# A change to a kernel

A Trainium2 kernel in Tile. Each change is traced through the code before it is run; then its result is given, and at the end why.

## The inputs

From the reference program:

~~~python
kernel_name = 'mk_seq_postln_d1_jaxref_r4_233e1b'
_drawn_inputs = setup_inputs
def setup_inputs(seed: int=0):
    np.random.seed(seed)
    _w = jnp.asarray
    def _L0_attn_setup():
        import jax, jax.numpy as jnp
        import numpy as np
        D_MODEL = 512
        HEADS = 16
        HEAD_DIM = D_MODEL // HEADS
        key = jax.random.key(seed)
        k1, k2, k3 = jax.random.split(key, 3)
        B, S = (1, 512)
        x = jax.random.normal(k1, (B, S, D_MODEL), dtype=jnp.float32)
        Wqkv_w = jax.random.normal(k2, (D_MODEL + 2 * HEAD_DIM, D_MODEL), dtype=jnp.float32) * D_MODEL ** (-0.5)
        Wqkv_b = jnp.zeros((D_MODEL + 2 * HEAD_DIM,), dtype=jnp.float32)
        out_w = jax.random.normal(k3, (D_MODEL, D_MODEL), dtype=jnp.float32) * D_MODEL ** (-0.5)
        out_b = jnp.zeros((D_MODEL,), dtype=jnp.float32)
        return {'x': x, 'Wqkv_w': Wqkv_w, 'Wqkv_b': Wqkv_b, 'out_w': out_w, 'out_b': out_b}
    _L0_attn_in = _L0_attn_setup()
    def _L0_ffn_setup():
        import jax, jax.numpy as jnp
        import numpy as np
        B, S, D, E, FF, TOPK = (4, 512, 512, 8, 128, 2)
        key = jax.random.key(seed)
        k0, k1, k2, k3, k4 = jax.random.split(key, 5)
        x = jax.random.normal(k0, (B, S, D), dtype=jnp.float32)
        router_w = jax.random.normal(k1, (E, D), dtype=jnp.float32) * 0.02
        w1 = jax.random.normal(k2, (E, D, FF), dtype=jnp.float32) * 0.02
        w2 = jax.random.normal(k3, (E, FF, D), dtype=jnp.float32) * 0.02
        w3 = jax.random.normal(k4, (E, D, FF), dtype=jnp.float32) * 0.02
        return {'x': x, 'router_w': router_w, 'w1': w1, 'w2': w2, 'w3': w3}
    _L0_ffn_in = _L0_ffn_setup()
    _d = {'L0_attn_x': _L0_attn_in['x'], 'L0_attn_Wqkv_w': _L0_attn_in['Wqkv_w'], 'L0_attn_Wqkv_b': _L0_attn_in['Wqkv_b'], 'L0_attn_out_w': _L0_attn_in['out_w'], 'L0_attn_out_b': _L0_attn_in['out_b'], 'L0_ffn_router_w': _L0_ffn_in['router_w'], 'L0_ffn_w1': _L0_ffn_in['w1'], 'L0_ffn_w2': _L0_ffn_in['w2'], 'L0_ffn_w3': _L0_ffn_in['w3']}
    _x0 = _d['L0_attn_x']
    _d['L0_attn_x'] = jax.random.normal(jax.random.fold_in(jax.random.key(seed), 1), (2, 2048, 512), dtype=_x0.dtype)
    del _x0
    return _d
def setup_inputs(seed=0):
    import zlib
    import numpy as np
    out = dict(_drawn_inputs(seed))
    spreads = {'L0_attn_Wqkv_b': (0.0, 0.1), 'L0_attn_out_b': (0.0, 0.1)}
    factors = {'L0_ffn_router_w': 3.723, 'L0_ffn_w1': 3.29, 'L0_ffn_w2': 3.215, 'L0_ffn_w3': 3.214}
    for name, (base, spread) in spreads.items():
        noise = np.random.default_rng([zlib.crc32(name.encode()), seed]).standard_normal(out[name].shape)
        drawn = base * np.exp(spread * noise) if base else spread * noise
        out[name] = jnp.asarray(drawn.astype(out[name].dtype))
    for name, factor in factors.items():
        out[name] = (out[name] * factor).astype(out[name].dtype)
    return out
~~~

## The kernel

This version passes the check below.

~~~python
import math
from collections import deque
from contextlib import ExitStack
import concourse.bass as bass
import concourse.tile as tile
from concourse import mybir
from concourse._compat import with_exitstack
from concourse.masks import make_identity
F32 = mybir.dt.float32
BF16 = mybir.dt.bfloat16
U32 = mybir.dt.uint32
I32 = mybir.dt.int32
AF = mybir.ActivationFunctionType
ALU = mybir.AluOpType
AX = mybir.AxisListType
PSUM = bass.MemoryType.PSUM
P = 128
HD = 32
NG = 4
TG = 4
GT = TG * P
MASKED = -1.0e30
EPS = 1e-5
LIMIT = 1.0e20
@with_exitstack
def mqa_postln_moe_postln(
    ctx: ExitStack,
    tc: tile.TileContext,
    x: bass.AP,
    wqkv: bass.AP,
    bqkv: bass.AP,
    wout: bass.AP,
    bout: bass.AP,
    wrouter: bass.AP,
    w1: bass.AP,
    w2: bass.AP,
    w3: bass.AP,
    out: bass.AP,
):
    nc = tc.nc
    B, S, D = x.shape
    E, _, FF = w1.shape
    NHH = D // P
    NDC = D // P
    GPB = S // GT
    NGRP = B * GPB
    NT = NGRP * TG
    TPB = GPB * TG
    EB = 4
    scale = 1.0 / math.sqrt(HD)
    const = ctx.enter_context(tc.tile_pool(name="const", bufs=1))
    wts = ctx.enter_context(tc.tile_pool(name="wts", bufs=1))
    def quad(g):
        return slice(g * HD, (g + 1) * HD)
    def mm(*args, **kwargs):
        return tc.keep_in_program_order(nc.tensor.matmul(*args, **kwargs))
    def tr(*args):
        return tc.keep_in_program_order(nc.tensor.transpose(*args))
    ident = const.tile([P, P], F32, name="ident")
    make_identity(nc, ident)
    ident_b = const.tile([P, P], BF16, name="ident_b")
    nc.vector.tensor_copy(ident_b, ident)
    ones = const.tile([P, HD], F32, name="ones")
    nc.vector.memset(ones, 1.0)
    mask_qk = const.tile([P, NHH, P], BF16, name="mask_qk")
    mask_kq = const.tile([P, NHH, P], BF16, name="mask_kq")
    for m, step, ch in ((mask_qk, -1, 1), (mask_kq, 1, -1)):
        nc.gpsimd.memset(m, 0.0)
        nc.gpsimd.affine_select(
            out=m, in_=m, compare_op=ALU.is_ge, fill=MASKED, base=0,
            pattern=[[0, NHH], [step, P]], channel_multiplier=ch,
        )
    neg = const.tile([P, P], BF16, name="neg")
    nc.vector.memset(neg, 0.0)
    for g in range(NG):
        nc.vector.memset(neg[g * HD : g * HD + 2, :], -1.0)
    shifts = []
    for i in range(2):
        sh = const.tile([P, NHH, NG, HD], BF16, name=f"shift{i}")
        nc.vector.memset(sh, 0.0)
        shifts.append(sh)
    iota_e = const.tile([P, TG, E], F32, name="iota_e")
    nc.gpsimd.iota(
        iota_e, pattern=[[0, TG], [1, E]], base=0, channel_multiplier=0,
        allow_small_or_imprecise_dtypes=True,
    )
    neg_half = const.tile([P, TG], F32, name="neg_half")
    nc.vector.memset(neg_half, -0.5)
    fine = const.tile([P, NT, D // HD], F32, name="fine")
    bq_sb = const.tile([P, NHH], F32, name="bq_sb")
    bkv_sb = const.tile([P, 1], F32, name="bkv_sb")
    bo_sb = const.tile([P, D], F32, name="bo_sb")
    wqT = wts.tile([P, NDC, D], F32, name="wqT")
    wkvT = wts.tile([P, NDC, NG, HD], F32, name="wkvT")
    woT = wts.tile([P, NHH, D], F32, name="woT")
    wrT = wts.tile([P, NDC, E], F32, name="wrT")
    w1_sb = wts.tile([P, NDC, E, FF], BF16, name="w1_sb")
    w3_sb = wts.tile([P, NDC, E, FF], BF16, name="w3_sb")
    w2_sb = wts.tile([P, E, D], BF16, name="w2_sb")
    def run(full):
        es = ExitStack()
        kvp = es.enter_context(tc.tile_pool(name="kv", bufs=GPB + 1))
        grp = es.enter_context(tc.tile_pool(name="grp", bufs=2))
        x1p = es.enter_context(tc.tile_pool(name="x1p", bufs=3))
        att = es.enter_context(tc.tile_pool(name="att", bufs=2))
        ptp = es.enter_context(tc.tile_pool(name="pt", bufs=3))
        ffn = es.enter_context(tc.tile_pool(name="ffn", bufs=2))
        sml = es.enter_context(tc.tile_pool(name="sml", bufs=4))
        psc = es.enter_context(tc.tile_pool(name="psc", bufs=2, space=PSUM))
        psa = es.enter_context(tc.tile_pool(name="psa", bufs=1, space=PSUM))
        psm = es.enter_context(tc.tile_pool(name="psm", bufs=3, space=PSUM))
        def pair():
            return psc.tile([P, 2, NHH, P], F32, tag="sc", name="sc")
        def bank(dtype=F32, shape=(P, 512)):
            return psm.tile(list(shape), dtype, tag="m", name="m")
        def load_x(G):
            b, gi = divmod(G, GPB)
            xt = grp.tile([P, TG, D], F32, tag="x", name="xt")
            nc.sync.dma_start(
                xt, x[b, gi * GT : (gi + 1) * GT, :].rearrange("(t p) d -> p t d", p=P)
            )
            return xt
        def prep_weights():
            wq_n = grp.tile([P, NHH, D], F32, tag="qT", name="wq_n")
            wkv_n = ffn.tile([2 * HD, D], F32, tag="a", name="wkv_n")
            wo_n = grp.tile([P, NHH, D], F32, tag="qT", name="wo_n")
            wr_n = ffn.tile([E, D], F32, tag="a", name="wr_n")
            nc.scalar.dma_start(wkv_n, wqkv[D:, :])
            nc.scalar.dma_start(wq_n, wqkv[:D, :].rearrange("(h p) d -> p h d", p=P))
            with nc.allow_non_contiguous_dma(reason="a few hundred bias elements"):
                nc.scalar.dma_start(bq_sb, bqkv[:D].rearrange("(h p) -> p h", p=P))
                for g in range(NG):
                    lo = D + (HD if g == NG - 1 else 0)
                    nc.scalar.dma_start(
                        bkv_sb[quad(g), :], bqkv[lo : lo + HD].rearrange("(p o) -> p o", o=1)
                    )
            nc.scalar.dma_start(bo_sb, bout.partition_broadcast(P))
            nc.scalar.dma_start(wo_n, wout.rearrange("(h p) d -> p h d", p=P))
            nc.scalar.dma_start(wr_n, wrouter)
            for dc in range(NDC):
                dcs = slice(dc * P, (dc + 1) * P)
                t = bank()
                tr(t[:, : 2 * HD], wkv_n[:, dcs], ident[: 2 * HD, : 2 * HD])
                nc.vector.tensor_copy(
                    wkvT[:, dc, : NG - 1, :],
                    t[:, None, :HD].to_broadcast([P, NG - 1, HD]),
                )
                nc.vector.tensor_copy(wkvT[:, dc, NG - 1, :], t[:, HD : 2 * HD])
            for dst, src in ((wqT, wq_n), (woT, wo_n)):
                for dc in range(NDC):
                    t = bank()
                    for hh in range(NHH):
                        tr(
                            t[:, hh * P : (hh + 1) * P],
                            src[:, hh, dc * P : (dc + 1) * P], ident,
                        )
                    nc.vector.tensor_copy(dst[:, dc, :], t)
            t = bank()
            for dc in range(NDC):
                tr(t[:, dc * E : (dc + 1) * E], wr_n[:, dc * P : (dc + 1) * P], ident[:E, :E])
            nc.vector.tensor_copy(wrT, t[:, : NDC * E].rearrange("p (c e) -> p c e", c=NDC))
        def load_experts():
            for w_sb, w in ((w1_sb, w1), (w3_sb, w3)):
                for dc in range(NDC):
                    nc.gpsimd.dma_start(
                        w_sb[:, dc, :, :],
                        w[:, dc * P : (dc + 1) * P, :].rearrange("e p f -> p e f"),
                    )
            nc.gpsimd.dma_start(w2_sb, w2.rearrange("e p d -> p e d"))
        kT, v, qTs = {}, {}, {}
        def project(G, xt):
            st = {}
            def turn(t):
                if t == 0:
                    st["xT"] = grp.tile([P, NDC, GT], F32, tag="xT", name="xT", bufs=1)
                p_t = bank()
                for dc in range(NDC):
                    tr(p_t[:, dc * P : (dc + 1) * P], xt[:, t, dc * P : (dc + 1) * P], ident)
                nc.scalar.copy(
                    st["xT"][:, :, t * P : (t + 1) * P],
                    p_t.rearrange("p (c k) -> p c k", c=NDC),
                )
                nc.gpsimd.tensor_add(xt[:, t, :], xt[:, t, :], bo_sb)
            def keys():
                kT_g = kvp.tile([P, GT], F32, tag="kT", name="kT_g")
                v_g = kvp.tile([P, TG, HD], F32, tag="v", name="v_g")
                kT[G], v[G] = kT_g, v_g
                p_kv = bank()
                for dc in range(NDC):
                    mm(
                        p_kv, wkvT[:, dc, :, :].rearrange("p g d -> p (g d)"), st["xT"][:, dc, :],
                        start=(dc == 0), stop=(dc == NDC - 1),
                    )
                last = quad(NG - 1)
                vT = grp.tile([P, GT], F32, tag="vT", name="vT", bufs=1)
                nc.scalar.activation(
                    kT_g[: last.start, :], p_kv[: last.start, :], AF.Identity,
                    bias=bkv_sb[: last.start, :],
                )
                nc.scalar.activation(
                    vT[last, :], p_kv[last, :], AF.Identity, bias=bkv_sb[last, :]
                )
                nc.vector.tensor_scalar(
                    kT_g[last, :], p_kv[:HD, :], bkv_sb[:HD, :], None, ALU.add
                )
                st["vT"] = vT
            def values():
                last = quad(NG - 1)
                p_v = bank()
                for t in range(TG):
                    tr(
                        p_v[:, t * HD : (t + 1) * HD], st["vT"][last, t * P : (t + 1) * P],
                        ident[last, last],
                    )
                nc.vector.tensor_copy(
                    v[G], p_v[:, : TG * HD].rearrange("p (t d) -> p t d", t=TG)
                )
            def queries(hh):
                if hh == 0:
                    qTs[G] = grp.tile([P, TG, NHH, P], F32, tag="qT", name="qT")
                p_q = bank()
                for dc in range(NDC):
                    mm(
                        p_q, wqT[:, dc, hh * P : (hh + 1) * P], st["xT"][:, dc, :],
                        start=(dc == 0), stop=(dc == NDC - 1),
                    )
                nc.scalar.activation(
                    qTs[G][:, :, hh, :], p_q.rearrange("p (t k) -> p t k", t=TG),
                    AF.Identity, bias=bq_sb[:, hh : hh + 1],
                )
            items = [(0.5, lambda t=t: turn(t)) for t in range(TG)]
            items += [(3.4, keys)]
            items += [(3.4, lambda hh=hh: queries(hh)) for hh in range(NHH)]
            items += [(0.4, values)]
            return items
        def shift_steps(T):
            G, t = divmod(T, TG)
            b, gi = divmod(G, GPB)
            qT = qTs[G]
            n = 1 + (gi + t if full else 0)
            st = {}
            def first():
                st["pmax"] = att.tile([P, NHH, NG, GPB - 1 + TG], F32, tag="pmax", name="pmax")
            def tile_max(kt, i):
                ps = [pair() for _ in range(2)]
                diag = kt == t
                if diag:
                    for g in range(NG):
                        mm(ps[g // 2][:, g % 2, :, :], ident_b, mask_qk, start=True, stop=False)
                for hh in range(NHH):
                    for g in range(NG):
                        mm(
                            ps[g // 2][:, g % 2, hh, :], qT[quad(g), t, hh, :],
                            kT[G][quad(g), kt * P : (kt + 1) * P],
                            start=not diag, stop=not diag or hh == NHH - 1,
                        )
                for g2 in range(2):
                    nc.vector.tensor_reduce(
                        st["pmax"][:, :, 2 * g2 : 2 * g2 + 2, i].rearrange("p h g -> p g h"),
                        ps[g2], AX.X, ALU.max,
                    )
            def group_max(c, hh, i):
                ps = [pair() for _ in range(2)]
                for g in range(NG):
                    mm(
                        ps[g // 2][:, g % 2, :, :].rearrange("p h k -> p (h k)"),
                        qT[quad(g), t, hh, :], kT[b * GPB + c][quad(g), :],
                        start=True, stop=True,
                    )
                for g2 in range(2):
                    nc.vector.tensor_reduce(
                        st["pmax"][:, hh, 2 * g2 : 2 * g2 + 2, i],
                        ps[g2].rearrange("p g h k -> p g (h k)"), AX.X, ALU.max,
                    )
            def parts():
                mx = sml.tile([P, NHH, NG], F32, tag="mx", name="mx")
                nc.vector.tensor_reduce(mx, st["pmax"][:, :, :, :n], AX.X, ALU.max)
                sh = shifts[T % 2]
                nc.vector.tensor_copy(sh[:, :, :, 0], mx)
                nc.vector.tensor_sub(sh[:, :, :, 1], mx, sh[:, :, :, 0])
            def turned():
                sh = shifts[T % 2]
                p_t = bank(BF16, (P, NHH, P))
                for hh in range(NHH):
                    tr(p_t[:, hh, :], sh[:, hh, :, :].rearrange("p g d -> p (g d)"), ident_b)
                shT = att.tile([P, NHH, P], BF16, tag="shT", name="shT")
                nc.vector.tensor_copy(shT, p_t)
                shTs[T] = shT
            steps = [first, lambda: tile_max(t, 0)]
            if full:
                steps += [lambda kt=kt: tile_max(kt, 1 + kt) for kt in range(t)]
                steps += [
                    lambda c=c, hh=hh: group_max(c, hh, 1 + t + c)
                    for c in range(gi) for hh in range(NHH)
                ]
            return steps + [parts], turned
        shTs = {}
        def moments(y, mv):
            s = sml.tile([P, 6], F32, tag="st", name="st")
            nc.vector.bn_stats(s, y)
            nc.vector.bn_aggr(mv, s)
        def normalize(o, y, mv):
            r = sml.tile([P, 2], F32, tag="r", name="r")
            nc.vector.tensor_scalar(r[:, 1:2], mv[:, 1:2], EPS, None, ALU.add)
            nc.gpsimd.tensor_tensor(r[:, 0:1], r[:, 1:2], neg_half[:, 0:1], ALU.pow)
            nc.vector.tensor_scalar(r[:, 1:2], mv[:, 0:1], r[:, 0:1], -1.0, ALU.mult, ALU.mult)
            nc.scalar.activation(o, y, AF.Identity, bias=r[:, 1:2], scale=r[:, 0:1])
        x1s = {}
        def after(T, acc, c_sb, xt):
            G, t = divmod(T, TG)
            st = {}
            def sums():
                p_l = bank(F32, (P, NHH, P))
                for g in range(NG):
                    mm(p_l[quad(g), :, :], ones, acc[:, g, :, :], start=True, stop=True)
                lT = att.tile([P, D // HD, HD], F32, tag="lT", name="lT", bufs=1)
                nc.vector.transpose(
                    lT.rearrange("p a b -> p (a b)"), p_l.rearrange("p h k -> p (h k)")
                )
                nc.vector.tensor_scalar(fine[:, T, :], lT[:, :, 0], LIMIT, None, ALU.is_le)
                rl = sml.tile([P, D // HD], F32, tag="rl", name="rl")
                nc.vector.reciprocal(rl, lT[:, :, 0])
                nc.vector.tensor_copy(lT, rl[:, :, None].to_broadcast([P, D // HD, HD]))
                rT = att.tile([P, D], F32, tag="rT", name="rT", bufs=1)
                nc.vector.transpose(rT, lT.rearrange("p a b -> p (a b)"))
                ctxT = att.tile([P, NHH, P], F32, tag="ctxT", name="ctxT", bufs=1)
                nc.vector.tensor_mul(ctxT.rearrange("p h k -> p (h k)"), c_sb, rT)
                st["ctxT"] = ctxT
            def project_out():
                p_o = bank()
                for hh in range(NHH):
                    mm(
                        p_o, st["ctxT"][:, hh, :], woT[:, hh, :],
                        start=(hh == 0), stop=(hh == NHH - 1),
                    )
                if t == 0:
                    x1s[G] = x1p.tile([P, TG, D], F32, tag="x1", name="x1")
                y = x1s[G][:, t, :]
                nc.vector.tensor_add(y, p_o, xt[:, t, :])
                mv = sml.tile([P, 2], F32, tag="mv", name="mv")
                moments(y, mv)
                normalize(y, y, mv)
            return [(0.9, sums), (3.4, project_out)]
        def experts(G):
            b, gi = divmod(G, GPB)
            x1 = x1s[G]
            st = {}
            def route(t):
                if t == 0:
                    st["x1b"] = ffn.tile([P, NDC, GT], BF16, tag="x1b", name="x1b", bufs=1)
                    st["top"] = sml.tile([P, TG, 8], F32, tag="top", name="top")
                    st["idx"] = sml.tile([P, TG, 8], U32, tag="idx", name="idx")
                p_t = bank()
                for dc in range(NDC):
                    tr(p_t[:, dc * P : (dc + 1) * P], x1[:, t, dc * P : (dc + 1) * P], ident)
                x1T = ffn.tile([P, NDC, P], F32, tag="x1T", name="x1T")
                nc.scalar.copy(x1T, p_t.rearrange("p (c k) -> p c k", c=NDC))
                nc.gpsimd.tensor_copy(st["x1b"][:, :, t * P : (t + 1) * P], x1T)
                st["x1T", t] = x1T
            def score(t):
                p_r = bank()
                for dc in range(NDC):
                    mm(
                        p_r[:, :E], st["x1T", t][:, dc, :], wrT[:, dc, :],
                        start=(dc == 0), stop=(dc == NDC - 1),
                    )
                sc = sml.tile([P, E], F32, tag="sc", name="sc")
                nc.vector.tensor_copy(sc, p_r[:, :E])
                nc.vector.max(st["top"][:, t, :], sc)
                nc.vector.max_index(st["idx"][:, t, :], st["top"][:, t, :], sc)
                if t == TG - 1:
                    gates()
            def gates():
                top, idx = st["top"], st["idx"]
                w = sml.tile([P, 2, TG], F32, tag="w", name="w")
                den = sml.tile([P, TG], F32, tag="den", name="den")
                nc.vector.tensor_sub(den, top[:, :, 1], top[:, :, 0])
                nc.scalar.activation(w[:, 1, :], den, AF.Exp)
                nc.vector.tensor_scalar(den, w[:, 1, :], 1.0, 2.0, ALU.add, ALU.mult)
                nc.vector.reciprocal(w[:, 0, :], den)
                nc.vector.tensor_mul(w[:, 1, :], w[:, 1, :], w[:, 0, :])
                idf = sml.tile([P, TG, 2], F32, tag="idf", name="idf")
                nc.vector.tensor_copy(idf, idx[:, :, :2])
                gs = []
                for i in range(2):
                    gt = sml.tile([P, TG, E], F32, tag=f"gate{i}", name="gt")
                    nc.vector.tensor_tensor(
                        gt, iota_e, idf[:, :, i : i + 1].to_broadcast([P, TG, E]), ALU.is_equal
                    )
                    nc.vector.tensor_mul(gt, gt, w[:, i, :, None].to_broadcast([P, TG, E]))
                    gs.append(gt)
                nc.vector.tensor_add(gs[0], gs[0], gs[1])
                st["gate"] = gs[0]
            def up(t, j):
                if j == 0:
                    st["h", t] = ffn.tile([P, E, FF], BF16, tag="h", name="h", bufs=1)
                es_ = slice(j * EB, (j + 1) * EB)
                p1, p3 = bank(), bank()
                for p_h, w_sb in ((p1, w1_sb), (p3, w3_sb)):
                    for dc in range(NDC):
                        mm(
                            p_h, st["x1b"][:, dc, t * P : (t + 1) * P],
                            w_sb[:, dc, es_, :].rearrange("p e f -> p (e f)"),
                            start=(dc == 0), stop=(dc == NDC - 1),
                        )
                a = ffn.tile([P, EB, FF], F32, tag="a", name="a")
                af = a.rearrange("p e f -> p (e f)")
                nc.scalar.activation(af, p1, AF.Tanh, scale=0.5)
                nc.vector.scalar_tensor_tensor(af, af, 1.0, p1, ALU.add, ALU.mult)
                nc.gpsimd.tensor_mul(
                    a, a, st["gate"][:, t, es_, None].to_broadcast([P, EB, FF])
                )
                nc.vector.tensor_mul(
                    st["h", t][:, es_, :].rearrange("p e f -> p (e f)"), p3, af
                )
            def turn(t):
                p_t = bank(BF16, (P, E, P))
                for e in range(E):
                    tr(p_t[:, e, :], st["h", t][:, e, :], ident_b)
                hT = ffn.tile([P, E, P], BF16, tag="hT", name="hT")
                nc.scalar.copy(hT, p_t)
                st["hT", t] = hT
            def down(t):
                p_y = bank()
                for e in range(E):
                    mm(p_y, st["hT", t][:, e, :], w2_sb[:, e, :], start=(e == 0), stop=(e == E - 1))
                y = ffn.tile([P, D], F32, tag="y", name="y")
                nc.vector.tensor_add(y, p_y, x1[:, t, :])
                mv = sml.tile([P, 2], F32, tag="mv", name="mv")
                moments(y, mv)
                normalize(y, y, mv)
                s0 = gi * GT + t * P
                nc.sync.dma_start(out[b, s0 : s0 + P, :], y)
            items = []
            for t in range(TG + 1):
                if t < TG:
                    items.append((0.5, lambda t=t: route(t)))
                if t:
                    items.append((0.9, lambda t=t: score(t - 1)))
            for t in range(TG + 1):
                if t < TG:
                    items.append((1.7, lambda t=t: up(t, 0)))
                if t:
                    items.append((0.5, lambda t=t: turn(t - 1)))
                if t < TG:
                    items.append((1.7, lambda t=t: up(t, 1)))
                if t:
                    items.append((1.7, lambda t=t: down(t - 1)))
            return items
        def attend(T, shT, between):
            G, t = divmod(T, TG)
            b, gi = divmod(G, GPB)
            nk = gi * TG + t + 1
            qT = qTs[G]
            cs = psa.tile([P, NHH, P], F32, tag="cs", name="cs")
            st = {"acc": None}
            def scores(kt):
                Gk, tk = b * GPB + kt // TG, kt % TG
                diag = kt == nk - 1
                pT = ptp.tile([P, NG, NHH, P], F32, tag="pT", name="pT")
                ps = [pair() for _ in range(2)]
                if diag:
                    for g in range(NG):
                        mm(ps[g // 2][:, g % 2, :, :], ident_b, mask_kq, start=True, stop=False)
                for g in range(NG):
                    mm(
                        ps[g // 2][:, g % 2, :, :], kT[Gk][quad(g), tk * P : (tk + 1) * P],
                        qT[quad(g), t, :, :], start=not diag, stop=False,
                    )
                for g in range(NG):
                    mm(
                        ps[g // 2][:, g % 2, :, :], neg[quad(g), :], shT[quad(g), :, :],
                        start=False, stop=True,
                    )
                for g2 in range(2):
                    nc.scalar.activation(
                        pT[:, 2 * g2 : 2 * g2 + 2, :, :], ps[g2], AF.Exp, scale=scale
                    )
                if kt == 0:
                    st["acc"] = pT
                else:
                    first = st["acc"]
                    if kt == 1:
                        st["acc"] = att.tile([P, NG, NHH, P], F32, tag="acc", name="acc")
                    nc.vector.tensor_add(st["acc"], first, pT)
                return pT
            def weigh(kt, pT):
                Gk, tk = b * GPB + kt // TG, kt % TG
                for g in range(NG):
                    mm(
                        cs[quad(g), :, :], v[Gk][:, tk, :], pT[:, g, :, :],
                        start=(kt == 0), stop=(kt == nk - 1),
                    )
            last = None
            for kt in range(nk):
                pT = scores(kt)
                between(kt, nk)
                if last is not None:
                    weigh(kt - 1, last)
                last = pT
            weigh(nk - 1, last)
            c_sb = att.tile([P, D], F32, tag="c_sb", name="c_sb", bufs=1)
            nc.scalar.copy(c_sb, cs.rearrange("p h k -> p (h k)"))
            return st["acc"], c_sb
        queue = []
        count = [0]
        unit = [0]
        def put(due, items, wait=0, step=0):
            for us, f in items:
                queue.append((due, count[0], unit[0] + wait, us, f))
                wait += step
                count[0] += 1
            queue.sort(key=lambda q: q[:2])
        def take(any_=True):
            i = 0
            if not any_:
                ready = [i for i, q in enumerate(queue) if q[2] <= unit[0]]
                if not ready:
                    return None
                i = ready[0]
            _, _, _, us, f = queue.pop(i)
            f()
            return us
        units_left = sum(T % TPB + 1 for T in range(NT))
        work_left = NT * (0.9 + 3.4 + 0.5 + 0.9 + 3.4 + 0.5 + 1.7) + (NGRP - 1) * (
            0.5 * TG + 3.4 * (1 + NHH) + 0.4
        )
        xts = {0: load_x(0)}
        if not full:
            prep_weights()
            load_experts()
        for _, f in project(0, xts[0]):
            f()
        steps, turned = shift_steps(0)
        for s in steps:
            s()
        turned()
        debt = 0.0
        for T in range(NT):
            G, t = divmod(T, TG)
            if t == 0 and G + 1 < NGRP:
                xts[G + 1] = load_x(G + 1)
                put((G + 1) * TG - 1, project(G + 1, xts[G + 1]))
            while queue and queue[0][0] <= T:
                work_left -= take()
            more = T + 1 < NT
            steps, turned = shift_steps(T + 1) if more else ([], None)
            done = [0]
            def between(kt, nk):
                nonlocal debt, units_left, work_left
                upto = (kt + 1) * len(steps) // nk
                for s in steps[done[0] : upto]:
                    s()
                done[0] = upto
                debt += work_left / max(units_left, 1)
                units_left -= 1
                unit[0] += 1
                while queue and debt > 0:
                    us = take(False)
                    if us is None:
                        break
                    debt -= us
                    work_left -= us
                debt = min(debt, 4.0)
                if kt == nk - 1 and turned is not None:
                    turned()
            acc, c_sb = attend(T, shTs[T], between)
            put(T + 2, after(T, acc, c_sb, xts[G]), wait=2, step=1)
            if t == TG - 1:
                while queue and queue[0][0] <= T + 2:
                    work_left -= take()
                put(T + 9, experts(G))
        while queue:
            take()
        es.close()
    run(False)
    with tc.tile_pool(name="chk", bufs=1) as chk, tc.tile_pool(
        name="pck", bufs=1, space=PSUM
    ) as pck:
        worst = chk.tile([P, 1], F32, name="worst")
        nc.vector.tensor_reduce(worst, fine, AX.XY, ALU.min)
        p_w = pck.tile([1, P], F32, name="p_w")
        tr(p_w, worst, ident)
        low = chk.tile([1, 1], F32, name="low")
        nc.vector.tensor_reduce(low, p_w, AX.X, ALU.min)
        bad = chk.tile([1, 1], I32, name="bad")
        nc.vector.tensor_scalar(bad, low, -1.0, 1.0, ALU.mult, ALU.add)
        flag = nc.values_load(bad, min_val=0, max_val=1, skip_runtime_bounds_check_because="it is 1 less a flag that is 0 or 1")
    with tc.If(flag):
        run(True)
_INS = [
    'L0_attn_x', 'L0_attn_Wqkv_w', 'L0_attn_Wqkv_b', 'L0_attn_out_w', 'L0_attn_out_b',
    'L0_ffn_router_w', 'L0_ffn_w1', 'L0_ffn_w2', 'L0_ffn_w3',
]
def kernel(**inputs):
    import numpy as _np
    import concourse.bacc as _bacc
    import concourse.tile as _tile
    from concourse import mybir as _mybir
    from concourse.bass_utils import run_bass_kernel_spmd as _run
    nc = _bacc.Bacc("TRN2", target_bir_lowering=False, num_devices=1)
    arrays, args = {}, []
    for name in _INS:
        a = _np.ascontiguousarray(inputs[name])
        arrays[f"in_{name}_dram"] = a
        args.append(
            nc.dram_tensor(
                f"in_{name}_dram", a.shape, _mybir.dt.from_np(a.dtype), kind="ExternalInput"
            ).ap()
        )
    shape = tuple(inputs['L0_attn_x'].shape)
    args.append(nc.dram_tensor("out_0_dram", shape, F32, kind="ExternalOutput").ap())
    with _tile.TileContext(nc) as tc:
        mqa_postln_moe_postln(tc, *args)
    r = _run(nc, [arrays], core_ids=[0])
    return r.results[0]["out_0_dram"]
~~~

## The check

Each version is built for the chip and then run in the instruction-level simulator with its race detector on. The run must end, and the outputs must be finite and agree with the reference within bounds. A version can fail by a data race, a semaphore race, a deadlock, NaN or inf, wrong values, a read of memory that it has not written, or a refusal by the build. The simulator fills memory that was never written with NaN and refuses most reads of bytes that still belong to an earlier tile. Tile gives a tile its slot at its first write; tiles of one tag take their slots in the order in which the code first writes them, while other ready work may be reordered; a deadlock over slots is found when the kernel is built.

## Change 1, to the kernel above

~~~diff
--- before.py
+++ after.py
@@ -567,9 +567,7 @@
             acc, c_sb = attend(T, shTs[T], between)
             put(T + 2, after(T, acc, c_sb, xts[G]), wait=2, step=1)
             if t == TG - 1:
-                while queue and queue[0][0] <= T + 2:
-                    work_left -= take()
-                put(T + 9, experts(G))
+                put(T + 9, experts(G), wait=5)
         while queue:
             take()
         es.close()
~~~

### Trace

1. The one hunk is in `run`, at the end of the T loop under `if t == TG - 1:`. It deletes `while queue and queue[0][0] <= T + 2: work_left -= take()`, and `put(T + 9, experts(G))` gains `wait=5`. No operand, shape or bank changes. The emission order of `after(T)` relative to `load_x` and `project` changes, which touches tags "x" (bufs 2), "x1" (bufs 3), "m" and "xT".

2. Can `experts(G)` run before `after(4G+3)` has written x1? The `after` items have due T+2 and become ready at unit+2 and unit+3; experts have due T+9 and become ready at unit+5. `take(False)` picks the first ready entry in due order, and `take()` pops index 0. Whenever an expert item is ready, both `after` items are ready and sorted ahead. `x1 = x1s[G]` is evaluated at the put; `project_out` of T=4G had due 4G+2 and was forced at T=4G+2 at the latest. This closes.

3. Tag "x1": x1 of group G+3 is created by `project_out` of T=4G+12, put after that attend. Experts(G) have due 4G+12 and are forced at the start of T=4G+12. Three slots still suffice in this order.

4. Tag "x": `grp` has bufs=2, and only `load_x` takes this tag. xts[0] and xts[1] fill both slots, so xts[2], loaded at T=4, needs the release of xts[0]. Its last reader is `nc.vector.tensor_add(y, p_o, xt[:, t, :])` in `project_out` of `after(3)`. With the deleted loop, `after(3)` (due 5) was emitted at the end of T=3, before `load_x(2)`. Now it stays queued. Is it emitted before anything that depends on xts[2]?

5. Sizes: B=2, S=2048, GPB=4, NGRP=8, NT=32. `units_left` = 2·136 = 272. `work_left` = 32·11.3 + 7·19.4 = 497.4, so about 1.83 of debt per unit at the start.
 T=0, unit 1: four turns of project(1), debt about -0.17.
 T=1, units 2 and 3: keys, then sums(0); debt about -0.8.
 T=2, units 4 to 6: `project_out(0)` forced first, two queries taken, debt about -2.2.
 T=3: the rest of project(1) and after(1) are forced. Units 7 to 10 take sums(2) at 8 and project_out(2) at 9; at 10 debt is about 0.7 with nothing ready.

6. End of T=3, unit=10: `after(3)` is put with due 5, ready at 12 and 13; experts(0) with due 12, ready at 15.
 T=4: `xts[2] = load_x(2)` and `put(7, project(2, ...))`, ready at 10. The forcing loop takes only due <= 4, so `after(3)` stays.
 attend(4) has nk=5. Its first `between` raises unit to 11 and debt to about 2.5. The ready entries are project(2) only, because sums(3) needs unit 12. So turn(0) to turn(3) of group 2 are emitted, then keys, ahead of sums(3) and project_out(3).

7. Is that emission order binding? turn emits `tr(p_t[...], xt[:, t, ...], ident)`, and `tr` and `mm` are both wrapped in `tc.keep_in_program_order`. The p_t banks also precede p_l and p_o in tag "m". So TensorE must perform group 2's transposes before the matmuls of `sums` and `project_out` for T=3.

8. The cycle: the transposes of xts[2] wait for its DMA. The DMA is the first write of xts[2] and waits for the slot of xts[0]. That slot is released only after all accessors of xts[0], including the `tensor_add` of project_out(3). That add waits for the p_o matmuls, which are kept after the transposes. Reordering the DMA or VectorE work does not break it, since every link is a data need, a slot need or the kept TensorE order.

9. Does the debt estimate matter? Emission at unit 11 needs only debt > 0. Even a start of 0 plus about 1.8 gives that, and the 0.7 left at unit 10 adds margin. Later groups have the same pattern: project items are ready at once at T=4G, `after(4G-1)` two units later.

10. Other tags: "xT", "vT" and "qT" belong to project(2), which is only emitted earlier than `after(3)`. Their readers are keys, queries, values, `shift_steps` and attends already in order, so nothing there fails sooner.

11. Weighing: order inside the expert queue is sound, and no stale data is read, because the slot wait guards xts[0]. The slot wait closes a cycle with TensorE's kept order at T=4. It is certain in the emitted program and met when slots are scheduled at build, before any simulated value. The forecast is a deadlock over tag "x".

Verdict before the run: it deadlocks (chance of passing: 4 in 100).

### Result

The version deadlocked.

~~~text
DeadlockException: Deadlock detected!
Tile xt_852 (needed by I-853, InstDMACopy from kernel.py::119) is waiting for a slot of tag 'x' of pool 'grp' (bufs=2); all of that tag's slots are held by xt_135, xt_337.
If the tiles on a line above must be live at the same time, raise bufs= for their tag or give some of them another tag.
  line 611, in kernel: with _tile.TileContext(nc) as tc:
~~~

## Trying a fix

Steps 6 to 8 found it: xt_852 is group 2's tile, and xt_135 and xt_337, likely groups 0 and 1, hold both slots of tag "x". A repair must emit `project_out(3)` before `load_x(2)` and its transposes; a third 8 KiB slot would crowd SBUF.

~~~diff
--- before.py
+++ after.py
@@ -539,9 +539,9 @@
         for T in range(NT):
             G, t = divmod(T, TG)
-            if t == 0 and G + 1 < NGRP:
+            while queue and queue[0][0] <= T:
+                work_left -= take()
+            if t == 1 and G + 1 < NGRP:
                 xts[G + 1] = load_x(G + 1)
                 put((G + 1) * TG - 1, project(G + 1, xts[G + 1]))
-            while queue and queue[0][0] <= T:
-                work_left -= take()
             more = T + 1 < NT
             steps, turned = shift_steps(T + 1) if more else ([], None)
~~~

At T=4G+1 the forcing loop empties every entry due by then, including `after(4G-1)`, so the old tile's last reader precedes the load. Projection remains due at 4G+3, before `shift_steps(T + 1)` needs its queries. The risk is the later `sums`: at T=16 `c_sb` is emitted before `sums(15)`, but no TensorE work between them needs that copy. The SBUF total does not grow, so a pass is likely. Chance of passing: 88 in 100.

The patched version passed the check.

The run confirms that loading after the forcing loop at `t == 1` breaks the cycle; the patched version was not run on a chip. It cures the fault and keeps the deletion and `wait=5`, but each group's load and projection items after group 0 enter one T later. "A repair must emit `project_out(3)` before `load_x(2)`" asks too much: preceding the transposes suffices, so by the same rules moving only the `put` past the forcing loop at `t == 1` should do, though no run tried it. No run tested a third slot.

## Why change 1 failed

The deciding rule comes from the code: `tr` and `mm` carry `tc.keep_in_program_order`, so a transpose whose input tile still waits for a slot also holds back every later matmul, including those that the slot's last reader needs. The message confirms the slot half and does not print the TensorE half. In the passing kernel the drained loop `while queue and queue[0][0] <= T + 2` wrote `after(3)` before `load_x(2)`.

On a chip. The build stops while the instructions are being ordered, so no program exists and nothing reaches a chip.

The trace in hindsight. The cause was right, and the patched version's pass agrees with it. Steps 4, 7 and 8, with the emission order in step 6, decided it.

Step 5 is false in one number: "at 10 debt is about 0.7"; recounted, debt is -1.18 after `project_out(2)` and gains 1.77, giving 0.59. Step 6 repeats it: "debt to about 2.5" should be 2.37. Step 9 repeats "the 0.7 left at unit 10", again 0.59. The four turns still leave 0.37, so keys is taken as claimed.

The message settles the tag, pool, slot count and a waiting third tile. The kept TensorE order in step 7 rests on the wrapper's name and is not shown by the message. The trace named no second fault, and the patched version's run showed none.

To carry over. When a change delays the last use of a tile, check whether work on the tile that needs its slot is now written ahead of that use, or of work that the use needs, on an engine kept in program order.
